# A change to a kernel

A Trainium2 kernel in raw Bass. Each change is traced through the code before it is run; then its result is given, and at the end why.

## The inputs

The reference program's inputs, by name, type and shape:

~~~text
x: float32 [8, 64, 256]
ctx_1024: float32 [8, 1601, 256]
mask_BxS2_bf0: bool [8, 1601]
L0_xattn_Wq: float32 [256, 256]
L0_xattn_bq: float32 [256]
L0_xattn_Wk: float32 [256, 256]
L0_xattn_bk: float32 [256]
L0_xattn_Wv: float32 [256, 256]
L0_xattn_bv: float32 [256]
L0_xattn_Wo: float32 [256, 256]
L0_xattn_bo: float32 [256]
L0_attn_conv_w: float32 [256, 1, 4]
L0_attn_conv_b: float32 [256]
L0_attn_Wd: float32 [256, 256]
L0_attn_bd: float32 [256]
L0_attn_Wb: float32 [16, 256]
L0_attn_Wc: float32 [16, 256]
L0_attn_log_a: float32 [256, 16]
L0_attn_Wg: float32 [256, 256]
L0_attn_bg: float32 [256]
L0_attn_Wo: float32 [256, 256]
L0_attn_bo: float32 [256]
L0_ffn_Wr: float32 [256, 8]
L0_ffn_br: float32 [8]
L0_ffn_W1: float32 [8, 256, 1024]
L0_ffn_b1: float32 [8, 1024]
L0_ffn_W2: float32 [8, 1024, 256]
L0_ffn_b2: float32 [8, 256]
L1_xattn_Wq: float32 [256, 256]
L1_xattn_bq: float32 [256]
L1_xattn_Wk: float32 [256, 256]
L1_xattn_bk: float32 [256]
L1_xattn_Wv: float32 [256, 256]
L1_xattn_bv: float32 [256]
L1_xattn_Wo: float32 [256, 256]
L1_xattn_bo: float32 [256]
L1_xattn_gamma: float32 [256]
L1_xattn_beta: float32 [256]
L1_attn_W_in: float32 [256, 1024]
L1_attn_conv_w: float32 [512, 1, 3]
L1_attn_conv_b: float32 [512]
L1_attn_W_B: float32 [512, 16]
L1_attn_W_C: float32 [512, 16]
L1_attn_A: float32 [16]
L1_attn_D: float32 [512]
L1_attn_W_out: float32 [512, 256]
L1_ffn_Wg: float32 [8, 256]
L1_ffn_W1: float32 [8, 682, 256]
L1_ffn_W2: float32 [8, 682, 256]
L1_ffn_W3: float32 [8, 256, 682]
~~~

## The kernel

This version passes the check below. Parts that the changes do not touch are left out, as marked.

~~~python
from contextlib import ExitStack
import concourse.bass as bass
import numpy as np
from concourse import mybir
B, T, D = 8, 64, 256
S = 1601
TOK = B * T
NT = TOK // 128
NC = D // 128
REST = S - T
KT = 13
KLAST = S - 12 * 128
G = 7
H, HD = 16, 16
N = 16
E = 8
F0 = 1024
F1 = 682
F1C = [128] * 5 + [F1 - 5 * 128]
DI = 512
FMAX = float(np.finfo(np.float32).max)
def _places(sizes):
    at, out = 0, {}
    for name, n in sizes:
        out[name] = (at, n)
        at += n
    return out, at
COLS, NCOLS = _places([
    ("bq0", 2), ("bk0", 2), ("bv0", 2), ("conv0", 8), ("conv0b", 2), ("bd", 2), ("bg", 2),
    ("log_a", 32), ("bq1", 2), ("conv1", 12), ("conv1b", 4), ("D1", 4), ("A1", 1)])
ROWS, NROWS = _places([
    ("bo0", D), ("boa", D), ("bk1", D), ("bv1", D), ("bo1", D), ("gamma", D), ("beta", D), ("br", E)])
CONSTS, NCONSTS = _places([
    ("ident", 128), ("causal", T), ("parity", 2), ("iota", E), ("eps", 1), ("one", 1), ("minus1", 1),
    ("batch", NT * 128), ("state", 2 * N), ("ones", 128)])
W0N = NC * F0 + (F0 // 128) * D + F0 // 128 + NC
W1N = 2 * NC * F1 + 6 * D
NAT = KT * (D + 1)
CTT = NC * S
def perceiver(nc, x, first_ctx, ctx_t, ctx_n, mask, cols, rows, consts, w_x0, w_m0, w_bc0, w_r, w0,
              w_x1, w_in, w_out, w_bc1, w_g1, w1, out):
    f32, bf16, u8, u32 = mybir.dt.float32, mybir.dt.bfloat16, mybir.dt.uint8, mybir.dt.uint32
    i32 = mybir.dt.int32
    ALU, ACT, AX = mybir.AluOpType, mybir.ActivationFunctionType, mybir.AxisListType
    ctx = ExitStack()
    def sb(name, shape, dt=f32):
        return ctx.enter_context(nc.sbuf_tensor(name, shape, dt))
    def sem(name):
        return ctx.enter_context(nc.semaphore(name))
    def spread(ap, axis, n):
        ap = ap.unsqueeze(axis)
        shape = list(ap.shape)
        shape[axis] = n
        return ap.broadcast_to(shape)
    with ctx:
        x_tok = sb("x_tok", [128, NT, D])
        xb = sb("xb", [128, NT, D])
        xn = sb("xn", [128, NT, D])
        xnT = sb("xnT", [128, NC, TOK])
# ... lines 60 to 69 left out
        wr = sb("wr", [128, NC, E])
        wx1 = sb("wx1", [128, 4, NC, D])
        win = sb("win", [128, NC, 2 * DI])
        wout = sb("wout", [128, DI // 128, D])
        wbc1 = sb("wbc1", [128, DI // 128, 2 * N])
        wg1 = sb("wg1", [128, NC, E])
        arena = sb("arena", [128, 2 * W0N + 2 * W1N])
        cT = [arena[:, k * NAT:k * NAT + CTT].rearrange("p (c s) -> p c s", c=NC) for k in range(2)]
        cN = [arena[:, (2 + k) * NAT:(3 + k) * NAT].rearrange("p (k d) -> p k d", d=D + 1) for k in range(2)]
        cT2 = [arena[:, (2 + k) * NAT:(2 + k) * NAT + CTT].rearrange("p (c s) -> p c s", c=NC) for k in range(2)]
        wf0 = [arena[:, k * W0N:(k + 1) * W0N] for k in range(2)]
        wf1 = [arena[:, 2 * W0N + k * W1N:2 * W0N + (k + 1) * W1N] for k in range(2)]
        tail = arena[:, 4 * NAT:4 * NAT + 6 * 512]
        inp = [tail[:, c * 512:(c + 1) * 512] for c in range(NC)]
# ... lines 84 to 87 left out
        def area(at, *shape):
            n = int(np.prod(shape))
            v = work[:, at:at + n]
            names = "abcd"[:len(shape)]
            if len(shape) == 1:
                return v
            return v.rearrange(f"p ({' '.join(names)}) -> p {' '.join(names)}",
                               **{k: s for k, s in zip(names[1:], shape[1:])})
# ... lines 96 to 99 left out
        P = area(6272, NT, 4, 256)
        PT = area(10368, NT, 4, 256)
# ... lines 102 to 129 left out
        m8 = sb("m8", [128, NT, 8])
        i8 = sb("i8", [128, NT, 8], u32)
        topf = sb("topf", [B, 1])
        top = sb("top", [1, B], i32)
        hf = [area(k * 512, 8, T) for k in range(2)]
        hr = [area(1024 + k * 512, 8, T) for k in range(2)]
        yT = area(2048, NC, TOK)
        QT = area(0, NC, TOK)
        z1 = area(1024, NC, TOK)
        e1 = area(2048, NC, TOK)
        GT = area(3072, NC, TOK)
# ... lines 141 to 158 left out
        bank = [ctx.enter_context(nc.psum_tensor(f"bank{i}", [128, 512], f32)) for i in range(8)]
        def C(name, i=0, n=None, p=128):
            a, w = CONSTS[name]
            return cst[0:p, a + i:a + (w if n is None else i + n)]
        def L(name, i=0, n=1, p=128):
            a, _ = COLS[name]
            return col[0:p, a + i:a + i + n]
        def R(name, p=128):
            a, w = ROWS[name]
            return row[0:p, a:a + w]
        ident = C("ident")
        s_in = sem("s_in")
        s_w = sem("s_w")
        s_w2 = sem("s_w2")
        s_ctxT = [sem(f"s_ctxT{k}") for k in range(4)]
        s_sum_act = sem("s_sum_act")
        s_sum_dve = sem("s_sum_dve")
        s_ctxN = [sem(f"s_ctxN{k}") for k in range(2)]
        s_wf0 = [sem(f"s_wf0{k}") for k in range(2)]
        s_wf1 = [sem(f"s_wf1{k}") for k in range(2)]
        s_dve = sem("s_dve")
        s_act = sem("s_act")
# ... lines 181 to 187 left out
        s_x = sem("s_x")
# ... lines 189 to 213 left out
        s_yg, s_proj1 = sem("s_yg"), sem("s_proj1")
        s_ms, s_rt_ps, s_topf, s_topT, s_top = (sem("s_ms"), sem("s_rt_ps"), sem("s_topf"), sem("s_topT"),
                                                sem("s_top"))
        s_h_ps, s_hb, s_hr, s_y_ps, s_y, s_f0T = (sem("s_h_ps"), sem("s_hb"), sem("s_hr"), sem("s_y_ps"),
                                                  sem("s_y"), sem("s_f0T"))
        s_q1_ps, s_z1, s_e1, s_Q1, s_G_ps, s_GT, s_num = (sem("s_q1_ps"), sem("s_z1"), sem("s_e1"), sem("s_Q1"),
                                                          sem("s_G_ps"), sem("s_GT"), sem("s_num"))
        s_aT, s_proj2, s_var1, s_rstd1, s_x3b = (sem("s_aT"), sem("s_proj2"), sem("s_var1"), sem("s_rstd1"),
# ... lines 222 to 231 left out
        ORDER = [7, 6, 5, 4, 3, 2, 1, 0]
        SLOT = [0, 1, 2, 3, 2, 3, 1, 0]
        slots = [cT[0], cT[1], cT2[0], cT2[1]]
        seen = [sum(1 for j in range(i) if SLOT[j] == SLOT[i]) for i in range(8)]
        IN = 16 * 8
        GROUPS = B * G
        @block.sync
        def _(sp):
            def store():
                sp.wait_ge(s_x, 6)
                sp.dma_start(out, x_tok[:]).then_inc(s_out, 16)
                sp.wait_ge(s_out, 16)
            for dst, src in ((x_tok[:], x), (c0T, first_ctx), (wx0[:], w_x0), (cst[:], consts), (col[:], cols),
                             (row[:], rows.broadcast_to([128, NROWS]))):
                sp.dma_start(dst, src).then_inc(s_in, 16)
            for h in range(2):
                sp.dma_start(mask8[64 * h:64 * h + 64, :, :],
                             mask.rearrange("(t h) s -> h t s", h=2)[h].unsqueeze(0).broadcast_to([64, NT, T])
                             ).then_inc(s_in, 16)
            for i, b in enumerate(ORDER):
                if seen[i]:
                    last = max(j for j in range(i) if SLOT[j] == SLOT[i])
                    sp.wait_ge(s_sum_act, last + 1)
                    sp.wait_ge(s_sum_dve, last + 1)
                sp.dma_start(slots[SLOT[i]], ctx_t[b]).then_inc(s_ctxT[SLOT[i]], 16)
                if i == 3:
                    for dst, src in ((wm0[:], w_m0), (wbc0[:], w_bc0)):
                        sp.dma_start(dst, src).then_inc(s_w, 16)
            sp.dma_start(wx1[:], w_x1).then_inc(s_w, 16)
            for k in range(2):
                if k == 0:
                    sp.wait_ge(s_sum_act, 6)
                    sp.wait_ge(s_sum_dve, 6)
                sp.dma_start(cN[k][:, :, 0:D], ctx_n[k]).then_inc(s_ctxN[k], 16)
            for dst, src in ((wr[:], w_r), (win[:], w_in), (wout[:], w_out), (wbc1[:], w_bc1), (wg1[:], w_g1)):
                sp.dma_start(dst, src).then_inc(s_w2, 16)
            with sp.Fori(1, B // 2) as j:
                for k in range(2):
                    sp.wait_ge(s_kp, 2 * G * j + (G * k - G))
                    sp.dma_start(cT[k], ctx_t[bass.ds(2 * j + k, 1)].rearrange("o p c s -> (o p) c s")
                                 ).then_inc(s_ctxT[k], 16)
                    sp.wait_ge(s_kfree, 2 * G * j + (G * k - G + 2))
                    sp.dma_start(cN[k][:, :, 0:D], ctx_n[bass.ds(2 * j + k, 1)].rearrange("o p k d -> (o p) k d")
                                 ).then_inc(s_ctxN[k], 16)
            sp.wait_ge(s_top, 1)
            with sp.Fori(0, B // 2) as j:
                for k in range(2):
                    sp.wait_ge(s_y, 2 * j + (k + 1))
                    e = sp.value_load(top[0:1, bass.ds(2 * j + k, 1)], min_val=0, max_val=E - 1)
                    sp.dma_start(wf0[k], w0[bass.ds(e, 1)].rearrange("o p n -> (o p) n")).then_inc(s_wf0[k], 16)
            for k in range(2):
                sp.dma_start(wf1[k], w1[k]).then_inc(s_wf1[k], 16)
            with sp.Fori(1, E // 2) as j:
                for k in range(2):
                    sp.wait_ge(s_hfree, 12 * j + (6 * k - 4))
                    sp.dma_start(wf1[k], w1[bass.ds(2 * j + k, 1)].rearrange("o p n -> (o p) n")
                                 ).then_inc(s_wf1[k], 16)
            store()
        @block.gpsimd
        def _(pool):
            gp = nc.gpsimd
            gp.memset(vbd[:], 0.0).then_inc(s_vz, 1)
            pool.wait_ge(s_vz, 1)
            gp.memset(vbd[0:64, :, :, 32:33], 1.0).then_inc(s_pool, 1)
            pool.wait_ge(s_pool, 1)
            gp.memset(vbd[64:128, :, :, 33:34], 1.0).then_inc(s_vz, 1)
            pool.wait_ge(s_vz, 2)
            pool.wait_ge(s_in, IN)
            gp.tensor_tensor(xb[:], x_tok[:], spread(R("bo0"), 1, NT), ALU.add).then_inc(s_xb, 1)
            pool.wait_ge(s_x, 1)
            gp.tensor_copy(sel[:], spread(C("state", p=96), 2, 128)).then_inc(s_sel, 1)
            gp.tensor_tensor(xb[:], x_tok[:], spread(R("boa"), 1, NT), ALU.add).then_inc(s_xb, 1)
            gp.memset(ym[:], 0.0).then_inc(s_yadd, 2)
            for m in range(2):
                for c in range(NC):
                    gp.memset(dec[m][c].rearrange("p (b t) -> p b t", t=T)[:, :, 0:1], 0.0).then_inc(s_yadd, 1)
            pool.wait_ge(s_sum_act, 6)
            pool.wait_ge(s_sum_dve, 6)
            for k in range(2):
                gp.memset(cN[k][:, :, D:D + 1], 1.0).then_inc(s_yadd, 1)
            pool.wait_ge(s_yadd, 8)
            with pool.Fori(0, N // 4) as j:
                for k in range(2):
                    for m in range(2):
                        for c in range(NC):
                            n = 4 * j + (2 * k + m)
                            pool.wait_ge(s_ssm, 6 * n + (12 + 5 + c))
                            pool.wait_ge(s_yadd, 2 * n + (8 + c - 1))
                            gp.tensor_tensor(ym[:, c, :], ym[:, c, :], hc[m][c], ALU.add).then_inc(s_yadd, 1)
            pool.wait_ge(s_xn, 4 * NT)
            gp.tensor_tensor(xb[:], xn[:], spread(R("bo1"), 1, NT), ALU.add).then_inc(s_xb, 1)
            gp.tensor_tensor(x_tok[:], x_tok[:], spread(R("beta"), 1, NT), ALU.add).then_inc(s_x3b, 1)
        @block.scalar
        def _(act):
            sa = nc.scalar
            steps = [0]
            def own(ins):
                steps[0] += 1
                ins.then_inc(s_act, 1)
                act.wait_ge(s_act, steps[0])
            def rstd_of(n, s_ready, s_done):
                act.wait_ge(s_ready, n)
                own(sa.activation(lnv[:], mv[:, :, 1], ACT.Ln, bias=C("eps")))
                sa.activation(rstd[:], lnv[:], ACT.Exp, scale=-0.5).then_inc(s_done, 1)
            def xnT_evac(n):
                act.wait_ge(s_xnT_ps, n)
                sa.copy(xnT[:, 0, :], bank[6][:]).then_inc(s_xnT, 1)
            def sums(i):
                b = ORDER[i]
                act.wait_ge(s_ctxT[SLOT[i]], 16 * (seen[i] + 1))
                v = slots[SLOT[i]][:, 0, 0:S]
                sa.activation(v[:, 0:REST], v[:, 0:REST], ACT.Copy, accum_out=csum[:, 0, b:b + 1]).then_inc(s_sum_act, 1)
# ... lines 344 to 374 left out
            act.wait_ge(s_vr, 1)
            sa.copy(vr8[0:B, :], bank[0][0:B, 0:D]).then_inc(s_vr8, 1)
            act.wait_ge(s_oT_ps, 1)
            sa.activation(oT[:, 0, :], bank[6][:], ACT.Identity, bias=L("bv0", 0)).then_inc(s_oT, 1)
            sa.activation(aneg[:], L("log_a", 0, 32), ACT.Exp).then_inc(s_an, 1)
            rstd_of(2, s_var, s_rstd)
            xnT_evac(2)
            for c in range(NC):
# ... lines 383 to 398 left out
                    def decay(m):
                        n = 4 * j + (2 * k + m)
                        for c in range(NC):
                            act.wait_ge(s_ssm, 6 * n + (3 + c))
                            d3 = dec[m][c].rearrange("p (b t) -> p b t", t=T)[:, :, 1:T]
                            dt3 = dt[:, c, :].rearrange("p (b t) -> p b t", t=T)[:, :, 1:T]
                            sa.activation(d3, dt3, ACT.Exp, scale=aneg[:, c, bass.ds(n, 1)]).then_inc(s_decay, 1)
# ... lines 406 to 416 left out
                    for c in range(NC):
                        sa.copy(ktc[:, bass.ds(2 * j + k, 1), c, :].rearrange("p o d -> p (o d)"),
                                bank[2 + 2 * k + c][:, 0:D + 1]).then_inc(s_ktc, 1)
            rstd_of(3, s_var, s_rstd)
            xnT_evac(3)
            with act.Fori(0, B // 2) as j:
                for k in range(2):
                    b = 2 * j + k
                    act.wait_ge(s_hb, b + 1)
                    act.wait_ge(s_y, b + 1)
                    sa.activation(hr[k], hf[k], ACT.Relu).then_inc(s_hr, 1)
            rstd_of(4, s_var, s_rstd)
            xnT_evac(4)
            for c in range(NC):
                act.wait_ge(s_z1, c + 1)
                sa.activation(e1[:, c, :], z1[:, c, :], ACT.Exp, bias=C("minus1")).then_inc(s_e1, 1)
            act.wait_ge(s_G_ps, 1)
            sa.copy(GT[:, 0, :], bank[2][:]).then_inc(s_GT, 1)
            act.wait_ge(s_G_ps, 3)
            sa.copy(sr[0:1, :], bank[4][0:1, :]).then_inc(s_GT, 1)
            rstd_of(1, s_var1, s_rstd1)
            sa.activation(da1[:, 0:1], L("A1", p=N), ACT.Exp).then_inc(s_ea1, 1)
            rstd_of(5, s_var, s_rstd)
            xnT_evac(5)
            for c in range(4):
                act.wait_ge(s_in_ps, 5 + c)
                sa.activation(sres[:, c, :], bank[4 + c][:], ACT.Silu).then_inc(s_res, 1)
            for c in range(4):
                act.wait_ge(s_cv1, c + 1)
                sa.activation(xs1[:, c, :], xc1[:, c, :], ACT.Silu).then_inc(s_xs1, 1)
            rstd_of(6, s_var, s_rstd)
            xnT_evac(6)
            act.wait_ge(s_gd, 1)
            sa.activation(g2[:, :, 1], g2[:, :, 0], ACT.Exp).then_inc(s_ge1, 1)
# ... lines 451 to 458 left out
        def _(dve):
            v = nc.vector
            steps = [0]
            def mark(ins):
                steps[0] += 1
                ins.then_inc(s_dve, 1)
                return steps[0]
            def own(ins):
                dve.wait_ge(s_dve, mark(ins))
            def moments(src, done):
                for t in range(NT):
                    last = mark(v.bn_stats(stats[:, t, :], src[:, t, :]))
                dve.wait_ge(s_dve, last)
                for t in range(NT):
                    ins = v.bn_aggr(mv[:, t, :], stats[:, t, :])
                    if t == NT - 1:
                        ins.then_inc(done, 1)
                    else:
                        mark(ins)
            def normalise(n):
                moments(x_tok, s_var)
                dve.wait_ge(s_rstd, n)
                dve.wait_ge(s_var, n)
                for t in range(NT):
                    v.tensor_scalar(xn[:, t, :], x_tok[:, t, :], mv[:, t, 0:1], rstd[:, t:t + 1],
                                    ALU.subtract, ALU.mult).then_inc(s_xn, 1)
                dve.wait_ge(s_xnT_ps, n)
                v.tensor_copy(xnT[:, 1, :], bank[7][:]).then_inc(s_xnT, 1)
            def sums(i):
                b = ORDER[i]
                dve.wait_ge(s_ctxT[SLOT[i]], 16 * (seen[i] + 1))
                v.reduce_sum(csum[:, 1, b:b + 1], slots[SLOT[i]][:, 1, 0:REST], AX.X).then_inc(s_sum_dve, 1)
# ... lines 491 to 535 left out
            def heads(ap):
                return ap.rearrange("p j (c a) -> p c j a", a=2)
# ... lines 538 to 568 left out
            for t in range(NT):
                dve.wait_ge(s_proj0, t + 1)
                ins = v.tensor_tensor(x_tok[:, t, :], xb[:, t, :], bank[t][:, 0:D], ALU.add)
                if t < NT - 1:
                    mark(ins)
            ins.then_inc(s_x, 1)
            dve.wait_ge(s_x, 1)
            dve.wait_ge(s_dve, steps[0])
            dve.wait_ge(s_an, 1)
            v.tensor_scalar(aneg[:], aneg[:], -1.0, None, ALU.mult).then_inc(s_aneg, 1)
            v.tensor_scalar(g2[:, 0:NC, 0:1], L("bg", 0, 2).unsqueeze(2), -1.0, None, ALU.mult).then_inc(s_aneg, 1)
            mark(v.tensor_scalar(R("bk1"), R("bk1"), 1.0, None, ALU.add))
            normalise(2)
# ... lines 582 to 661 left out
            for t in range(NT):
                dve.wait_ge(s_proj1, t + 1)
                ins = v.tensor_tensor(x_tok[:, t, :], xb[:, t, :], bank[t][:, 0:D], ALU.add)
                if t < NT - 1:
                    mark(ins)
            ins.then_inc(s_x, 1)
            dve.wait_ge(s_x, 2)
            dve.wait_ge(s_dve, steps[0])
            normalise(3)
            dve.wait_ge(s_xnT, 6)
            for c in range(NC):
                v.reduce_sum(msum[:, c, :], xnT[:, c, :].rearrange("p (b t) -> p b t", t=T), AX.X).then_inc(s_ms, 1)
            dve.wait_ge(s_rt_ps, 1)
            own(v.scalar_tensor_tensor(sc[:], bank[0][0:B, 0:E], 1.0 / T, R("br", p=B), ALU.mult, ALU.add))
            own(v.max(m8[0:B, 0, :], sc[:]))
            own(v.max_index(i8[0:B, 0, :], m8[0:B, 0, :], sc[:]))
            v.tensor_copy(topf[:], i8[0:B, 0, 0:1]).then_inc(s_topf, 1)
            dve.wait_ge(s_topT, 1)
            v.tensor_copy(top[:], bank[1][0:1, 0:B]).then_inc(s_top, 1)
            v.memset(yT[:, 0, 0:1], 0.0).then_inc(s_y, 2)
            dve.wait_ge(s_y, 2)
            with dve.Fori(0, B // 2) as j:
                for k in range(2):
                    b = 2 * j + k
                    dve.wait_ge(s_h_ps, b + 1)
                    dve.wait_ge(s_wf0[k], 16 * j + 16)
                    v.tensor_tensor(hf[k], bank[2 + k][:].rearrange("p (f t) -> p f t", t=T),
                                    spread(wf0[k][:, W0N - 10:W0N - 2], 2, T), ALU.add).then_inc(s_hb, 1)
                    dve.wait_ge(s_y_ps, b + 1)
                    v.tensor_tensor(yT[:, :, bass.ds(b * T, T)], bank[4 + k][:, 0:128].rearrange("p (c t) -> p c t", t=T),
                                    spread(wf0[k][:, W0N - 2:W0N], 2, T), ALU.add).then_inc(s_y, 1)
            for t in range(NT):
                dve.wait_ge(s_f0T, t + 1)
                ins = v.tensor_tensor(x_tok[:, t, :], x_tok[:, t, :], bank[t][:, 0:D], ALU.add)
                if t < NT - 1:
                    mark(ins)
            ins.then_inc(s_x, 1)
            dve.wait_ge(s_x, 3)
            dve.wait_ge(s_dve, steps[0])
            normalise(4)
            for c in range(NC):
                dve.wait_ge(s_q1_ps, c + 1)
                v.tensor_scalar(z1[:, c, :], bank[c][:], L("bq1", c), 1.0, ALU.add, ALU.add).then_inc(s_z1, 1)
# ... lines 705 to 735 left out
            dve.wait_ge(s_x3b, 1)
            v.tensor_tensor(x_tok[:], x_tok[:], y1[:], ALU.add).then_inc(s_x, 1)
            dve.wait_ge(s_x, 4)
            dve.wait_ge(s_ea1, 1)
            own(v.tensor_scalar(da1[:, 0:1], da1[:, 0:1], 1.0, None, ALU.add))
            own(v.reciprocal(da1[:, 1:2], da1[:, 0:1]))
            own(v.tensor_copy(dec1[0:N, :], da1[:, 1:2].broadcast_to([N, TOK])))
# ... lines 743 to 762 left out
            for t in range(NT):
                dve.wait_ge(s_proj3, t + 1)
                ins = v.tensor_tensor(x_tok[:, t, :], x_tok[:, t, :], bank[t][:, 0:D], ALU.add)
                if t < NT - 1:
                    mark(ins)
            ins.then_inc(s_x, 1)
            dve.wait_ge(s_x, 5)
            dve.wait_ge(s_dve, steps[0])
            v.memset(hid[0], 0.0).then_inc(s_hid, 2)
            dve.wait_ge(s_hid, 2)
            normalise(6)
            dve.wait_ge(s_lg, 1)
# ... lines 775 to 789 left out
                last = mark(v.tensor_scalar(gt[:, t, :], C("iota"), ixf[:, t, 0:1], g2[:, t, 2:3], ALU.is_equal, ALU.mult))
                last = mark(v.tensor_scalar(gtmp[:, t, :], C("iota"), ixf[:, t, 1:2], g2[:, t, 1:2], ALU.is_equal, ALU.mult))
# ... lines 792 to 795 left out
                def gather(k):
                    for t in range(NT):
                        if t < NT - 1:
                            dve.wait_ge(s_o_ps, 6 * j + (3 * k + t + 1))
                        else:
                            dve.wait_ge(s_hfree, 12 * j + (6 * k + 8))
                        dve.wait_ge(s_ofree, 8 * j + (4 * k + t + 1))
                        v.scalar_tensor_tensor(x_tok[:, t, :], bank[4 + t][:, 0:D], gt[:, t, bass.ds(2 * j + k, 1)],
                                               x_tok[:, t, :], ALU.mult, ALU.add).then_inc(s_ofree, 1)
# ... lines 805 to 815 left out
        def _(pe):
            te = nc.tensor
            mm = te.matmul
            def transposes(n):
                for t in range(NT):
                    pe.wait_ge(s_xn, NT * (n - 1) + t + 1)
                    for c in range(NC):
                        last = te.transpose(bank[6 + c][:, 128 * t:128 * t + 128], xn[:, t, 128 * c:128 * c + 128], ident)
                last.then_inc(s_xnT_ps, 1)
                pe.wait_ge(s_xnT, 2 * n)
            def project(dst, w, moving, m=0):
                for d in range(NC):
                    last = mm(dst, w[:, d, m:m + 128], moving[:, d, :], start=(d == 0), stop=(d == NC - 1))
                return last
            def token_major(dst, src, w, t, n=NC, at=0):
                for d in range(n):
                    last = mm(dst[:, at:at + D], src[:, d, 128 * t:128 * t + 128], w[:, d, :], start=(d == 0), stop=(d == n - 1))
                return last
# ... lines 834 to 892 left out
            pe.wait_ge(s_oT, 2)
            for t in range(NT):
                token_major(bank[t], oT, wx0[:, 3], t).then_inc(s_proj0, 1)
            transposes(2)
            pe.wait_ge(s_w, 16 * 3)
            pe.wait_ge(s_x, 1)
            for c in range(NC):
                project(bank[c][:], wm0[:, 1], xnT, 128 * c).then_inc(s_m0_ps, 1)
            pe.wait_ge(s_xc0, 2)
            for c in range(NC):
# ... lines 903 to 913 left out
                    def broadcast_b(m):
                        n = 4 * j + (2 * k + m)
                        pe.wait_ge(s_ssm, 6 * n + 8)
                        mm(bank[6][:], sel[:, bass.ds(n, 1), :].rearrange("p o m -> p (o m)"), bcs[:],
                           start=True, stop=True).then_inc(s_B, 1)
                    def broadcast_c(m):
                        n = 4 * j + (2 * k + m)
                        pe.wait_ge(s_ssm, 6 * n + 12)
                        mm(bank[7][:], sel[:, bass.ds(n + N, 1), :].rearrange("p o m -> p (o m)"), bcs[:],
                           start=True, stop=True).then_inc(s_C, 1)
# ... lines 924 to 958 left out
            pe.wait_ge(s_yg, 2)
            for t in range(NT):
                token_major(bank[t], ym, wm0[:, 2], t).then_inc(s_proj1, 1)
            transposes(3)
            pe.wait_ge(s_ms, 2)
            pe.wait_ge(s_w2, 16 * 5)
            pe.wait_ge(s_x, 2)
            for d in range(NC):
                last = mm(bank[0][0:B, 0:E], msum[:, d, :], wr[:, d, :], start=(d == 0), stop=(d == 1))
            last.then_inc(s_rt_ps, 1)
            pe.wait_ge(s_topf, 1)
            te.transpose(bank[1][0:1, 0:B], topf[:], C("ident", 0, B, p=B)).then_inc(s_topT, 1)
            with pe.Fori(0, B // 2) as j:
                for k in range(2):
                    b = 2 * j + k
                    fw1 = wf0[k][:, 0:NC * F0].rearrange("p (c f) -> p c f", c=NC)
                    fw2 = wf0[k][:, NC * F0:NC * F0 + 8 * D].rearrange("p (f d) -> p f d", f=8)
                    pe.wait_ge(s_wf0[k], 16 * j + 16)
                    pe.wait_ge(s_y, b + 1)
                    for f in range(8):
                        for d in range(NC):
                            last = mm(bank[2 + k][:, T * f:T * f + T], fw1[:, d, 128 * f:128 * f + 128],
                                      xnT[:, d, bass.ds(b * T, T)], start=(d == 0), stop=(d == 1))
                    last.then_inc(s_h_ps, 1)
                    pe.wait_ge(s_hr, b + 1)
                    for c in range(NC):
                        for f in range(8):
                            last = mm(bank[4 + k][:, T * c:T * c + T], fw2[:, f, 128 * c:128 * c + 128], hr[k][:, f, :],
                                      start=(f == 0), stop=(f == 7))
                    last.then_inc(s_y_ps, 1)
            pe.wait_ge(s_y, 2 + B)
            for t in range(NT):
                for c in range(NC):
                    last = te.transpose(bank[t][:, 128 * c:128 * c + 128], yT[:, c, 128 * t:128 * t + 128], ident)
                last.then_inc(s_f0T, 1)
            transposes(4)
            pe.wait_ge(s_x, 3)
            for c in range(NC):
                project(bank[c][:], wx1[:, 0], xnT, 128 * c).then_inc(s_q1_ps, 1)
            pe.wait_ge(s_Q1, 2)
            pe.wait_ge(s_ktc, 4 + 2 * B)
# ... lines 1000 to 1007 left out
            for c in range(NC):
                for d in range(NC):
                    mm(bank[c][:], wx1[:, 2, d, 128 * c:128 * c + 128], GT[:, d, :], start=(d == 0), stop=False)
                mm(bank[c][:], R("bv1", p=1)[:, 128 * c:128 * c + 128], sr[0:1, :], start=False, stop=True).then_inc(s_num, 1)
            pe.wait_ge(s_aT, 2)
            for t in range(NT):
                token_major(bank[2 + t], aT, wx1[:, 3], t).then_inc(s_proj2, 1)
            transposes(5)
            for m in range(8):
                project(bank[m][:], win, xnT, 128 * m).then_inc(s_in_ps, 1)
            pe.wait_ge(s_xs1, 4)
            pe.wait_ge(s_res, 4)
# ... lines 1020 to 1025 left out
            pe.wait_ge(s_y2, 4)
            for t in range(NT):
                token_major(bank[t], y2, wout, t, 4).then_inc(s_proj3, 1)
            transposes(6)
            for t in range(NT):
                for d in range(NC):
                    last = mm(bank[4][:, E * t:E * t + E], xnT[:, d, 128 * t:128 * t + 128], wg1[:, d, :],
# ... lines 1033 to 1036 left out
                def hidden(q):
                    i, k, f = q % 2, q // 6, q % 6
                    w = F1C[f]
                    if f == 0:
                        pe.wait_ge(s_wf1[k], 16 * j + 16)
                    pe.wait_ge(s_hid, 12 * j + (q + 1))
                    for h in range(2):
                        for d in range(NC):
                            at = (NC * h + d) * F1 + 128 * f
                            last = mm(bank[2 * i + h][0:w, :], wf1[k][:, at:at + w], xnT[:, d, :],
                                      start=(d == 0), stop=(d == 1))
                    last.then_inc(s_h12, 1)
# ... lines 1049 to 1066 left out
_OUT = ((128, NT, D), "float32")
def kernel(**inputs):
# ... lines 1069 to 1074 left out
    def feature_rows(w, n):
        return w.reshape(n, 128, -1).transpose(1, 0, 2)
    def columns(v):
        return v.reshape(-1, 128).T
    ctx = np.concatenate([a["ctx_1024"][:, T:], a["ctx_1024"][:, :T]], axis=1)
    ctx_t = ctx.transpose(0, 2, 1).reshape(B, NC, 128, S).transpose(0, 2, 1, 3)
    ctx_n = np.zeros((B, KT * 128, D), np.float32)
    ctx_n[:, :S] = ctx
    ctx_n = ctx_n.reshape(B, KT, 128, D).transpose(0, 2, 1, 3)
# ... lines 1084 to 1086 left out
    cols = {
        "bq0": columns(a["L0_xattn_bq"]), "bk0": columns(a["L0_xattn_bk"]), "bv0": columns(a["L0_xattn_bv"]),
        "conv0": feature_rows(a["L0_attn_conv_w"].reshape(D, 4), 2).reshape(128, 8),
        "conv0b": columns(a["L0_attn_conv_b"]), "bd": columns(a["L0_attn_bd"]), "bg": columns(a["L0_attn_bg"]),
        "log_a": feature_rows(a["L0_attn_log_a"], 2).reshape(128, 32), "bq1": columns(a["L1_xattn_bq"]),
        "conv1": feature_rows(a["L1_attn_conv_w"].reshape(DI, 3), 4).reshape(128, 12),
        "conv1b": columns(a["L1_attn_conv_b"]), "D1": columns(a["L1_attn_D"]), "A1": a1}
    rows = {"bo0": a["L0_xattn_bo"], "boa": a["L0_attn_bo"], "bk1": a["L1_xattn_bk"], "bv1": a["L1_xattn_bv"],
            "bo1": a["L1_xattn_bo"], "gamma": a["L1_xattn_gamma"], "beta": a["L1_xattn_beta"], "br": a["L0_ffn_br"]}
    p = np.arange(128)
    batch = np.zeros((128, NT, 128), np.float32)
# ... lines 1098 to 1101 left out
    consts = {
# ... lines 1103 to 1105 left out
        "iota": np.tile(np.arange(E, dtype=np.float32), (128, 1)),
# ... lines 1107 to 1109 left out
    def three(*names):
        return np.stack([feature_rows(a[n].T, 2) for n in names], 1)
    w0 = np.concatenate([
        a["L0_ffn_W1"].reshape(E, NC, 128, F0).transpose(0, 2, 1, 3).reshape(E, 128, -1),
        a["L0_ffn_W2"].reshape(E, 8, 128, D).transpose(0, 2, 1, 3).reshape(E, 128, -1),
        a["L0_ffn_b1"].reshape(E, 8, 128).transpose(0, 2, 1),
        a["L0_ffn_b2"].reshape(E, NC, 128).transpose(0, 2, 1)], 2)
    w3 = np.zeros((E, 6 * 128, D), np.float32)
    w3[:, :F1] = a["L1_ffn_W3"].transpose(0, 2, 1)
    w1 = np.concatenate(
        [a[n].transpose(0, 2, 1).reshape(E, NC, 128, F1).transpose(0, 2, 1, 3).reshape(E, 128, -1)
         for n in ("L1_ffn_W1", "L1_ffn_W2")] + [w3.reshape(E, 6, 128, D).transpose(0, 2, 1, 3).reshape(E, 128, -1)], 2)
    arrays = {
# ... lines 1123 to 1129 left out
        "w_m0": three("L0_attn_Wd", "L0_attn_Wg", "L0_attn_Wo"),
        "w_bc0": feature_rows(np.concatenate([a["L0_attn_Wb"], a["L0_attn_Wc"]], 0).T, 2),
        "w_r": feature_rows(a["L0_ffn_Wr"], 2), "w0": w0,
        "w_x1": three("L1_xattn_Wq", "L1_xattn_Wk", "L1_xattn_Wv", "L1_xattn_Wo"),
        "w_in": feature_rows(a["L1_attn_W_in"], 2), "w_out": feature_rows(a["L1_attn_W_out"], 4),
        "w_bc1": feature_rows(np.concatenate([a["L1_attn_W_B"], a["L1_attn_W_C"]], 1), 4),
        "w_g1": feature_rows(a["L1_ffn_Wg"].T, 2), "w1": w1}
    nc = bacc.Bacc("TRN2", target_bir_lowering=False, num_devices=1)
    fed, args = {}, []
    for name, v in arrays.items():
        v = np.ascontiguousarray(v)
        fed[f"in_{name}"] = v
        args.append(nc.dram_tensor(f"in_{name}", v.shape, mybir.dt.from_np(v.dtype), kind="ExternalInput").ap())
    shape, dtype = _OUT
    out = nc.dram_tensor("out", shape, mybir.dt.from_np(np.dtype(dtype)), kind="ExternalOutput").ap()
# ... lines 1145 to 1148 left out
~~~

## The check

Each version is built for the chip and then run in the instruction-level simulator with its race detector on. The run must end, and the outputs must be finite and agree with the reference within bounds. A version can fail by a data race, a semaphore race, a deadlock, NaN or inf, wrong values, a read of memory that it has not written, or a refusal by the build. The simulator fills memory that was never written with NaN and refuses most reads of bytes that still belong to an earlier tile.

## Change 1, to the kernel above

~~~diff
--- before.py
+++ after.py
@@ -2,6 +2,7 @@
 import concourse.bass as bass
 import numpy as np
 from concourse import mybir
+STAGES = 6
 B, T, D = 8, 64, 256
 S = 1601
 TOK = B * T
@@ -33,11 +34,11 @@
 CONSTS, NCONSTS = _places([
     ("ident", 128), ("causal", T), ("parity", 2), ("iota", E), ("eps", 1), ("one", 1), ("minus1", 1),
     ("batch", NT * 128), ("state", 2 * N), ("ones", 128)])
-W0N = NC * F0 + (F0 // 128) * D + F0 // 128 + NC
+W0N = NC * F0 + (F0 // 128) * D + F0 // 128
 W1N = 2 * NC * F1 + 6 * D
 NAT = KT * (D + 1)
 CTT = NC * S
-def perceiver(nc, x, first_ctx, ctx_t, ctx_n, mask, cols, rows, consts, w_x0, w_m0, w_bc0, w_r, w0,
+def perceiver(nc, x, first_ctx, ctx_t, ctx_n, mask, cols, rows, consts, w_x0, w_m0, w_bc0, w_r, w0, b_f0,
               w_x1, w_in, w_out, w_bc1, w_g1, w1, out):
     f32, bf16, u8, u32 = mybir.dt.float32, mybir.dt.bfloat16, mybir.dt.uint8, mybir.dt.uint32
     i32 = mybir.dt.int32
@@ -77,7 +78,7 @@
         cT = [arena[:, k * NAT:k * NAT + CTT].rearrange("p (c s) -> p c s", c=NC) for k in range(2)]
         cN = [arena[:, (2 + k) * NAT:(3 + k) * NAT].rearrange("p (k d) -> p k d", d=D + 1) for k in range(2)]
         cT2 = [arena[:, (2 + k) * NAT:(2 + k) * NAT + CTT].rearrange("p (c s) -> p c s", c=NC) for k in range(2)]
-        wf0 = [arena[:, k * W0N:(k + 1) * W0N] for k in range(2)]
+        wf0 = [arena[:, k * W0N:(k + 1) * W0N] for k in range(4)]
         wf1 = [arena[:, 2 * W0N + k * W1N:2 * W0N + (k + 1) * W1N] for k in range(2)]
         tail = arena[:, 4 * NAT:4 * NAT + 6 * 512]
         inp = [tail[:, c * 512:(c + 1) * 512] for c in range(NC)]
@@ -130,10 +131,13 @@
         m8 = sb("m8", [128, NT, 8])
         i8 = sb("i8", [128, NT, 8], u32)
         topf = sb("topf", [B, 1])
+        hot = sb("hot", [B, E])
         top = sb("top", [1, B], i32)
-        hf = [area(k * 512, 8, T) for k in range(2)]
-        hr = [area(1024 + k * 512, 8, T) for k in range(2)]
-        yT = area(2048, NC, TOK)
+        b2t = sb("b2t", [E, D])
+        hf = [area(k * F0, F0) for k in range(2)]
+        hb = [area(2048 + k * F0, 8, 128) for k in range(2)]
+        hr = [area(4096 + k * F0, 8, 128) for k in range(2)]
+        hott = area(6144, TOK)
         QT = area(0, NC, TOK)
         z1 = area(1024, NC, TOK)
         e1 = area(2048, NC, TOK)
@@ -174,7 +178,8 @@
         s_sum_act = sem("s_sum_act")
         s_sum_dve = sem("s_sum_dve")
         s_ctxN = [sem(f"s_ctxN{k}") for k in range(2)]
-        s_wf0 = [sem(f"s_wf0{k}") for k in range(2)]
+        s_wa0 = [sem(f"s_wa0{k}") for k in range(4)]
+        s_wb0 = [sem(f"s_wb0{k}") for k in range(4)]
         s_wf1 = [sem(f"s_wf1{k}") for k in range(2)]
         s_dve = sem("s_dve")
         s_act = sem("s_act")
@@ -214,8 +219,9 @@
         s_yg, s_proj1 = sem("s_yg"), sem("s_proj1")
         s_ms, s_rt_ps, s_topf, s_topT, s_top = (sem("s_ms"), sem("s_rt_ps"), sem("s_topf"), sem("s_topT"),
                                                 sem("s_top"))
-        s_h_ps, s_hb, s_hr, s_y_ps, s_y, s_f0T = (sem("s_h_ps"), sem("s_hb"), sem("s_hr"), sem("s_y_ps"),
-                                                  sem("s_y"), sem("s_f0T"))
+        s_hot, s_hot_ps, s_hott = sem("s_hot"), sem("s_hot_ps"), sem("s_hott")
+        s_h_ps, s_hf0, s_hf1, s_hT_ps, s_hb, s_hr, s_y_ps = (sem("s_h_ps"), sem("s_hf0"), sem("s_hf1"), sem("s_hT_ps"), sem("s_hb"),
+                                                     sem("s_hr"), sem("s_y_ps"))
         s_q1_ps, s_z1, s_e1, s_Q1, s_G_ps, s_GT, s_num = (sem("s_q1_ps"), sem("s_z1"), sem("s_e1"), sem("s_Q1"),
                                                           sem("s_G_ps"), sem("s_GT"), sem("s_num"))
         s_aT, s_proj2, s_var1, s_rstd1, s_x3b = (sem("s_aT"), sem("s_proj2"), sem("s_var1"), sem("s_rstd1"),
@@ -238,7 +244,7 @@
         @block.sync
         def _(sp):
             def store():
-                sp.wait_ge(s_x, 6)
+                sp.wait_ge(s_x, STAGES)
                 sp.dma_start(out, x_tok[:]).then_inc(s_out, 16)
                 sp.wait_ge(s_out, 16)
             for dst, src in ((x_tok[:], x), (c0T, first_ctx), (wx0[:], w_x0), (cst[:], consts), (col[:], cols),
@@ -258,12 +264,14 @@
                     for dst, src in ((wm0[:], w_m0), (wbc0[:], w_bc0)):
                         sp.dma_start(dst, src).then_inc(s_w, 16)
             sp.dma_start(wx1[:], w_x1).then_inc(s_w, 16)
+            if STAGES < 2:
+                return store()
             for k in range(2):
                 if k == 0:
                     sp.wait_ge(s_sum_act, 6)
                     sp.wait_ge(s_sum_dve, 6)
                 sp.dma_start(cN[k][:, :, 0:D], ctx_n[k]).then_inc(s_ctxN[k], 16)
-            for dst, src in ((wr[:], w_r), (win[:], w_in), (wout[:], w_out), (wbc1[:], w_bc1), (wg1[:], w_g1)):
+            for dst, src in ((wr[:], w_r), (b2t[:], b_f0), (win[:], w_in), (wout[:], w_out), (wbc1[:], w_bc1), (wg1[:], w_g1)):
                 sp.dma_start(dst, src).then_inc(s_w2, 16)
             with sp.Fori(1, B // 2) as j:
                 for k in range(2):
@@ -273,12 +281,21 @@
                     sp.wait_ge(s_kfree, 2 * G * j + (G * k - G + 2))
                     sp.dma_start(cN[k][:, :, 0:D], ctx_n[bass.ds(2 * j + k, 1)].rearrange("o p k d -> (o p) k d")
                                  ).then_inc(s_ctxN[k], 16)
+            if STAGES < 3:
+                return store()
             sp.wait_ge(s_top, 1)
-            with sp.Fori(0, B // 2) as j:
-                for k in range(2):
-                    sp.wait_ge(s_y, 2 * j + (k + 1))
-                    e = sp.value_load(top[0:1, bass.ds(2 * j + k, 1)], min_val=0, max_val=E - 1)
-                    sp.dma_start(wf0[k], w0[bass.ds(e, 1)].rearrange("o p n -> (o p) n")).then_inc(s_wf0[k], 16)
+            for t in range(NT):
+                chosen = [sp.value_load(top[0:1, 2 * t + h:2 * t + h + 1], min_val=0, max_val=E - 1) for h in range(2)]
+                for part, (lo, hi) in enumerate(((0, NC * F0), (NC * F0, W0N))):
+                    if t >= 2:
+                        sp.wait_ge((s_h_ps, s_y_ps)[part], (2 * (t - 1), t - 1)[part])
+                    for h, e in enumerate(chosen):
+                        k = (2 * t + h) % 4
+                        sp.dma_start(wf0[k][:, lo:hi], w0[bass.ds(e, 1), :, lo:hi].rearrange("o p n -> (o p) n")
+                                     ).then_inc((s_wa0, s_wb0)[part][k], 16)
+            if STAGES < 6:
+                return store()
+            sp.wait_ge(s_y_ps, NT)
             for k in range(2):
                 sp.dma_start(wf1[k], w1[k]).then_inc(s_wf1[k], 16)
             with sp.Fori(1, E // 2) as j:
@@ -298,6 +315,8 @@
             pool.wait_ge(s_vz, 2)
             pool.wait_ge(s_in, IN)
             gp.tensor_tensor(xb[:], x_tok[:], spread(R("bo0"), 1, NT), ALU.add).then_inc(s_xb, 1)
+            if STAGES < 2:
+                return
             pool.wait_ge(s_x, 1)
             gp.tensor_copy(sel[:], spread(C("state", p=96), 2, 128)).then_inc(s_sel, 1)
             gp.tensor_tensor(xb[:], x_tok[:], spread(R("boa"), 1, NT), ALU.add).then_inc(s_xb, 1)
@@ -318,6 +337,8 @@
                             pool.wait_ge(s_ssm, 6 * n + (12 + 5 + c))
                             pool.wait_ge(s_yadd, 2 * n + (8 + c - 1))
                             gp.tensor_tensor(ym[:, c, :], ym[:, c, :], hc[m][c], ALU.add).then_inc(s_yadd, 1)
+            if STAGES < 4:
+                return
             pool.wait_ge(s_xn, 4 * NT)
             gp.tensor_tensor(xb[:], xn[:], spread(R("bo1"), 1, NT), ALU.add).then_inc(s_xb, 1)
             gp.tensor_tensor(x_tok[:], x_tok[:], spread(R("beta"), 1, NT), ALU.add).then_inc(s_x3b, 1)
@@ -376,6 +397,8 @@
             sa.copy(vr8[0:B, :], bank[0][0:B, 0:D]).then_inc(s_vr8, 1)
             act.wait_ge(s_oT_ps, 1)
             sa.activation(oT[:, 0, :], bank[6][:], ACT.Identity, bias=L("bv0", 0)).then_inc(s_oT, 1)
+            if STAGES < 2:
+                return
             sa.activation(aneg[:], L("log_a", 0, 32), ACT.Exp).then_inc(s_an, 1)
             rstd_of(2, s_var, s_rstd)
             xnT_evac(2)
@@ -417,14 +440,23 @@
                     for c in range(NC):
                         sa.copy(ktc[:, bass.ds(2 * j + k, 1), c, :].rearrange("p o d -> p (o d)"),
                                 bank[2 + 2 * k + c][:, 0:D + 1]).then_inc(s_ktc, 1)
+            if STAGES < 3:
+                return
             rstd_of(3, s_var, s_rstd)
             xnT_evac(3)
-            with act.Fori(0, B // 2) as j:
-                for k in range(2):
-                    b = 2 * j + k
-                    act.wait_ge(s_hb, b + 1)
-                    act.wait_ge(s_y, b + 1)
-                    sa.activation(hr[k], hf[k], ACT.Relu).then_inc(s_hr, 1)
+            act.wait_ge(s_hot_ps, 1)
+            sa.copy(hott[0:E, :], bank[2][0:E, :]).then_inc(s_hott, 1)
+            for t in range(NT + 1):
+                if t < NT:
+                    act.wait_ge(s_h_ps, 2 * t + 1)
+                    sa.copy(hf[t % 2][:, 0:512], bank[2 * (t % 2)][:]).then_inc(s_hf0, 1)
+                if t:
+                    for i in range(2):
+                        act.wait_ge(s_hb, 4 * (t - 1) + 2 * i + 2)
+                        sa.activation(hr[(t - 1) % 2][:, 4 * i:4 * i + 4, :], hb[(t - 1) % 2][:, 4 * i:4 * i + 4, :],
+                                      ACT.Relu).then_inc(s_hr, 1)
+            if STAGES < 4:
+                return
             rstd_of(4, s_var, s_rstd)
             xnT_evac(4)
             for c in range(NC):
@@ -435,6 +467,8 @@
             act.wait_ge(s_G_ps, 3)
             sa.copy(sr[0:1, :], bank[4][0:1, :]).then_inc(s_GT, 1)
             rstd_of(1, s_var1, s_rstd1)
+            if STAGES < 5:
+                return
             sa.activation(da1[:, 0:1], L("A1", p=N), ACT.Exp).then_inc(s_ea1, 1)
             rstd_of(5, s_var, s_rstd)
             xnT_evac(5)
@@ -444,6 +478,8 @@
             for c in range(4):
                 act.wait_ge(s_cv1, c + 1)
                 sa.activation(xs1[:, c, :], xc1[:, c, :], ACT.Silu).then_inc(s_xs1, 1)
+            if STAGES < 6:
+                return
             rstd_of(6, s_var, s_rstd)
             xnT_evac(6)
             act.wait_ge(s_gd, 1)
@@ -574,6 +610,8 @@
             ins.then_inc(s_x, 1)
             dve.wait_ge(s_x, 1)
             dve.wait_ge(s_dve, steps[0])
+            if STAGES < 2:
+                return
             dve.wait_ge(s_an, 1)
             v.tensor_scalar(aneg[:], aneg[:], -1.0, None, ALU.mult).then_inc(s_aneg, 1)
             v.tensor_scalar(g2[:, 0:NC, 0:1], L("bg", 0, 2).unsqueeze(2), -1.0, None, ALU.mult).then_inc(s_aneg, 1)
@@ -667,6 +705,8 @@
             ins.then_inc(s_x, 1)
             dve.wait_ge(s_x, 2)
             dve.wait_ge(s_dve, steps[0])
+            if STAGES < 3:
+                return
             normalise(3)
             dve.wait_ge(s_xnT, 6)
             for c in range(NC):
@@ -678,26 +718,31 @@
             v.tensor_copy(topf[:], i8[0:B, 0, 0:1]).then_inc(s_topf, 1)
             dve.wait_ge(s_topT, 1)
             v.tensor_copy(top[:], bank[1][0:1, 0:B]).then_inc(s_top, 1)
-            v.memset(yT[:, 0, 0:1], 0.0).then_inc(s_y, 2)
-            dve.wait_ge(s_y, 2)
-            with dve.Fori(0, B // 2) as j:
-                for k in range(2):
-                    b = 2 * j + k
-                    dve.wait_ge(s_h_ps, b + 1)
-                    dve.wait_ge(s_wf0[k], 16 * j + 16)
-                    v.tensor_tensor(hf[k], bank[2 + k][:].rearrange("p (f t) -> p f t", t=T),
-                                    spread(wf0[k][:, W0N - 10:W0N - 2], 2, T), ALU.add).then_inc(s_hb, 1)
-                    dve.wait_ge(s_y_ps, b + 1)
-                    v.tensor_tensor(yT[:, :, bass.ds(b * T, T)], bank[4 + k][:, 0:128].rearrange("p (c t) -> p c t", t=T),
-                                    spread(wf0[k][:, W0N - 2:W0N], 2, T), ALU.add).then_inc(s_y, 1)
-            for t in range(NT):
-                dve.wait_ge(s_f0T, t + 1)
-                ins = v.tensor_tensor(x_tok[:, t, :], x_tok[:, t, :], bank[t][:, 0:D], ALU.add)
-                if t < NT - 1:
-                    mark(ins)
+            dve.wait_ge(s_topf, 1)
+            v.tensor_scalar(hot[:], C("iota", p=B), topf[:], None, ALU.is_equal).then_inc(s_hot, 1)
+            for t in range(NT + 1):
+                if t < NT:
+                    dve.wait_ge(s_h_ps, 2 * t + 2)
+                    v.tensor_copy(hf[t % 2][:, 512:F0], bank[2 * (t % 2) + 1][:]).then_inc(s_hf1, 1)
+                if t:
+                    q = t - 1
+                    dve.wait_ge(s_hT_ps, t)
+                    for i in range(2):
+                        for h in range(2):
+                            k = (2 * q + h) % 4
+                            dve.wait_ge(s_wb0[k], 16 * (q // 2 + 1))
+                            v.tensor_tensor(hb[q % 2][:, 4 * i:4 * i + 4, T * h:T * h + T],
+                                            bank[4 + i][:].rearrange("p (f t) -> p f t", t=128)[:, :, T * h:T * h + T],
+                                            spread(wf0[k][:, W0N - 8 + 4 * i:W0N - 4 + 4 * i], 2, T), ALU.add).then_inc(s_hb, 1)
+                    dve.wait_ge(s_y_ps, t)
+                    ins = v.tensor_tensor(x_tok[:, q, :], x_tok[:, q, :], bank[6 + q % 2][:, 0:D], ALU.add)
+                    if q < NT - 1:
+                        mark(ins)
             ins.then_inc(s_x, 1)
             dve.wait_ge(s_x, 3)
             dve.wait_ge(s_dve, steps[0])
+            if STAGES < 4:
+                return
             normalise(4)
             for c in range(NC):
                 dve.wait_ge(s_q1_ps, c + 1)
@@ -736,6 +781,8 @@
             dve.wait_ge(s_x3b, 1)
             v.tensor_tensor(x_tok[:], x_tok[:], y1[:], ALU.add).then_inc(s_x, 1)
             dve.wait_ge(s_x, 4)
+            if STAGES < 5:
+                return
             dve.wait_ge(s_ea1, 1)
             own(v.tensor_scalar(da1[:, 0:1], da1[:, 0:1], 1.0, None, ALU.add))
             own(v.reciprocal(da1[:, 1:2], da1[:, 0:1]))
@@ -768,6 +815,8 @@
             ins.then_inc(s_x, 1)
             dve.wait_ge(s_x, 5)
             dve.wait_ge(s_dve, steps[0])
+            if STAGES < 6:
+                return
             v.memset(hid[0], 0.0).then_inc(s_hid, 2)
             dve.wait_ge(s_hid, 2)
             normalise(6)
@@ -893,6 +942,8 @@
             pe.wait_ge(s_oT, 2)
             for t in range(NT):
                 token_major(bank[t], oT, wx0[:, 3], t).then_inc(s_proj0, 1)
+            if STAGES < 2:
+                return
             transposes(2)
             pe.wait_ge(s_w, 16 * 3)
             pe.wait_ge(s_x, 1)
@@ -959,38 +1010,59 @@
             pe.wait_ge(s_yg, 2)
             for t in range(NT):
                 token_major(bank[t], ym, wm0[:, 2], t).then_inc(s_proj1, 1)
+            if STAGES < 3:
+                return
             transposes(3)
             pe.wait_ge(s_ms, 2)
-            pe.wait_ge(s_w2, 16 * 5)
+            pe.wait_ge(s_w2, 16 * 6)
             pe.wait_ge(s_x, 2)
             for d in range(NC):
                 last = mm(bank[0][0:B, 0:E], msum[:, d, :], wr[:, d, :], start=(d == 0), stop=(d == 1))
             last.then_inc(s_rt_ps, 1)
             pe.wait_ge(s_topf, 1)
             te.transpose(bank[1][0:1, 0:B], topf[:], C("ident", 0, B, p=B)).then_inc(s_topT, 1)
-            with pe.Fori(0, B // 2) as j:
-                for k in range(2):
-                    b = 2 * j + k
-                    fw1 = wf0[k][:, 0:NC * F0].rearrange("p (c f) -> p c f", c=NC)
-                    fw2 = wf0[k][:, NC * F0:NC * F0 + 8 * D].rearrange("p (f d) -> p f d", f=8)
-                    pe.wait_ge(s_wf0[k], 16 * j + 16)
-                    pe.wait_ge(s_y, b + 1)
-                    for f in range(8):
+            pe.wait_ge(s_hot, 1)
+            mm(bank[2][0:E, :], hot[:], C("batch", p=B), start=True, stop=True).then_inc(s_hot_ps, 1)
+            pe.wait_ge(s_hott, 1)
+            def hidden0(t):
+                for i in range(2):
+                    for h in range(2):
+                        b = 2 * t + h
+                        k = b % 4
+                        if i == 0:
+                            pe.wait_ge(s_wa0[k], 16 * (b // 4 + 1))
+                        if t >= 2:
+                            pe.wait_ge((s_hf0, s_hf1)[i], t - 1)
                         for d in range(NC):
-                            last = mm(bank[2 + k][:, T * f:T * f + T], fw1[:, d, 128 * f:128 * f + 128],
-                                      xnT[:, d, bass.ds(b * T, T)], start=(d == 0), stop=(d == 1))
+                            at = F0 * d + 512 * i
+                            last = mm(bank[2 * (t % 2) + i][64 * h:64 * h + 64, :], xnT[:, d, T * b:T * b + T],
+                                      wf0[k][:, at:at + 512], start=(d == 0), stop=(d == 1))
                     last.then_inc(s_h_ps, 1)
-                    pe.wait_ge(s_hr, b + 1)
-                    for c in range(NC):
-                        for f in range(8):
-                            last = mm(bank[4 + k][:, T * c:T * c + T], fw2[:, f, 128 * c:128 * c + 128], hr[k][:, f, :],
-                                      start=(f == 0), stop=(f == 7))
-                    last.then_inc(s_y_ps, 1)
-            pe.wait_ge(s_y, 2 + B)
-            for t in range(NT):
-                for c in range(NC):
-                    last = te.transpose(bank[t][:, 128 * c:128 * c + 128], yT[:, c, 128 * t:128 * t + 128], ident)
-                last.then_inc(s_f0T, 1)
+            hidden0(0)
+            for t in range(NT):
+                if t < NT - 1:
+                    hidden0(t + 1)
+                pe.wait_ge(s_hf0, t + 1)
+                pe.wait_ge(s_hf1, t + 1)
+                if t:
+                    pe.wait_ge(s_hb, 4 * t)
+                for f in range(8):
+                    last = te.transpose(bank[4 + f // 4][:, 128 * (f % 4):128 * (f % 4) + 128],
+                                        hf[t % 2][:, 128 * f:128 * f + 128], ident)
+                last.then_inc(s_hT_ps, 1)
+                mm(bank[6 + t % 2][:, 0:D], hott[0:E, 128 * t:128 * t + 128], b2t[:], start=True, stop=False)
+                for i in range(2):
+                    pe.wait_ge(s_hr, 2 * t + i + 1)
+                    for h in range(2):
+                        k = (2 * t + h) % 4
+                        pe.wait_ge(s_wb0[k], 16 * (t // 2 + 1))
+                        for f in range(4 * i, 4 * i + 4):
+                            at = NC * F0 + D * f
+                            last = mm(bank[6 + t % 2][64 * h:64 * h + 64, 0:D], hr[t % 2][:, f, T * h:T * h + T],
+                                      wf0[k][:, at:at + D], start=False, stop=(f == 7))
+                last.then_inc(s_y_ps, 1)
+            if STAGES < 4:
+                return
             transposes(4)
             pe.wait_ge(s_x, 3)
             for c in range(NC):
@@ -1012,6 +1084,8 @@
             pe.wait_ge(s_aT, 2)
             for t in range(NT):
                 token_major(bank[2 + t], aT, wx1[:, 3], t).then_inc(s_proj2, 1)
+            if STAGES < 5:
+                return
             transposes(5)
             for m in range(8):
                 project(bank[m][:], win, xnT, 128 * m).then_inc(s_in_ps, 1)
@@ -1026,6 +1100,8 @@
             pe.wait_ge(s_y2, 4)
             for t in range(NT):
                 token_major(bank[t], y2, wout, t, 4).then_inc(s_proj3, 1)
+            if STAGES < 6:
+                return
             transposes(6)
             for t in range(NT):
                 for d in range(NC):
@@ -1112,8 +1188,7 @@
     w0 = np.concatenate([
         a["L0_ffn_W1"].reshape(E, NC, 128, F0).transpose(0, 2, 1, 3).reshape(E, 128, -1),
         a["L0_ffn_W2"].reshape(E, 8, 128, D).transpose(0, 2, 1, 3).reshape(E, 128, -1),
-        a["L0_ffn_b1"].reshape(E, 8, 128).transpose(0, 2, 1),
-        a["L0_ffn_b2"].reshape(E, NC, 128).transpose(0, 2, 1)], 2)
+        a["L0_ffn_b1"].reshape(E, 8, 128).transpose(0, 2, 1)], 2)
     w3 = np.zeros((E, 6 * 128, D), np.float32)
     w3[:, :F1] = a["L1_ffn_W3"].transpose(0, 2, 1)
     w1 = np.concatenate(
@@ -1130,6 +1205,7 @@
         "w_m0": three("L0_attn_Wd", "L0_attn_Wg", "L0_attn_Wo"),
         "w_bc0": feature_rows(np.concatenate([a["L0_attn_Wb"], a["L0_attn_Wc"]], 0).T, 2),
         "w_r": feature_rows(a["L0_ffn_Wr"], 2), "w0": w0,
+        "b_f0": a["L0_ffn_b2"],
         "w_x1": three("L1_xattn_Wq", "L1_xattn_Wk", "L1_xattn_Wv", "L1_xattn_Wo"),
         "w_in": feature_rows(a["L1_attn_W_in"], 2), "w_out": feature_rows(a["L1_attn_W_out"], 4),
         "w_bc1": feature_rows(np.concatenate([a["L1_attn_W_B"], a["L1_attn_W_C"]], 1), 4),
~~~

### Trace

1. The diff, in order.
 - `STAGES = 6`, with early returns in every engine block.
 - `W0N` loses `NC`. `wf0` grows from two to four arena slices. `perceiver` gains `b_f0`.
 - New tensors `hot` and `b2t`. `hf`, `hb`, `hr`, `hott` occupy work 0 to 6656. `yT` goes.
 - Semaphores `s_wa0[4]`, `s_wb0[4]`, `s_hot`, `s_hot_ps`, `s_hott`, `s_hf0`, `s_hf1`, `s_hT_ps` come. `s_wf0`, `s_y`, `s_f0T` go.
 - sync: six loads on `s_w2`, expert weights loaded in two parts per slot, and a wait before `wf1`.
 - scalar: the `hott` copy, half of each `hf` evacuation, and Relu in halves.
 - vector: `hot`, the other half of `hf`, bias into `hb`, and the residual add from banks 6 and 7.
 - tensor: one-hot matmul in bank 2, `hidden0` in banks 0 to 3, transposes in banks 4 and 5, output in banks 6 and 7.
 - Host: `w0` drops b2, and `b_f0` is fed.

2. Stage returns. All guards test `STAGES < 2..6`; with 6 none fires. `store` waits for `s_x` at 6 as before.

3. Arguments. The dict order `"w0"`, `"b_f0"`, `"w_x1"` matches the new signature. `b_f0` is [8, 256], as is `b2t`. `hot` and `b2t` add about 1 KiB per partition; the full space total cannot be formed.

4. Arena bounds. `W0N` = 2048 + 2048 + 8 = 4104 and `W1N` = 2728 + 1536 = 4264, so the arena is 16736 floats. `wf0[3]` is 12312:16416, inside it. Does it overwrite something live? It covers part of `cN[1]` (10023:13364) and of `tail` (13364:16436). The first load follows `sp.wait_ge(s_top, 1)`. That increment follows `s_topT`, and PE issued that transpose after its context matmuls and the `ym` projection. The Trainium skill's TensorE page says matmuls start and complete in program order, so the `cN` reads are over. `inp` belongs to the layer-0 mixer, which ended before `s_x` reached 2. The other `tail` names are in left-out lines.

5. Slot reuse by sync. For t=2 the slots are 0 and 1, last used by t=0. Part 0 waits `s_h_ps` >= 2, and `hidden0(0)` gives exactly 2. Part 1 waits `s_y_ps` >= 1, after the second layer of t=0. For t=3 the values are 4 and 2, with slots 2 and 3. DVE also reads the b1 bytes of part 1. Those adds raise `s_hb`, Relu waits for it, PE waits `s_hr`, then `s_y_ps` rises. That read is covered.

6. DMA counts. Each `s_wa0[k]` takes 16 at b=k and 16 at b=k+4. Waits are `16 * (b // 4 + 1)`: 16, then 32. Can the second DMA help meet a wait for 16? It is issued only after PE used the first load. For `s_wb0`, the DVE and PE waits for 16 both precede the `s_y_ps` value that releases the reload. No mixing.

7. `wf1[0]` starts at 8208, over `wf0[2]`. `sp.wait_ge(s_y_ps, NT)` puts its load after all four pairs are consumed, bias reads included.

8. Router and one-hot. `hot` compares iota [8, 8] with `topf` [8, 1], after `dve.wait_ge(s_topf, 1)`. `mm(bank[2][0:E, :], hot[:], C("batch", p=B))` contracts over 8 batches into [8, 512]. The fill of `batch` is left out; its name and width fit a batch-to-token indicator. Bank 2 was last read by the residual add, closed by `pe.wait_ge(s_x, 2)`. ACT copies to `hott`, and PE waits `s_hott` before bank 2 is rewritten by `hidden0(1)`. Bank 1 is still read by the `top` copy: could `hidden0(0)` overtake it? Its first matmul waits `s_wa0[0]`, whose DMA was issued after `s_top`. Bank 0's router read ended before `topf`.

9. `b2t` is one of the six loads on `s_w2`, and PE waits `16 * 6`, the full total, before using it or `wr`.

10. `hidden0` layout. lhsT is xnT [128, 64], rhs is W1 [128, 512], output is a bank at partitions 64h to 64h+63. `at = F0 * d + 512 * i` matches the host order (c, f). Does the h=1 `start` destroy h=0? The PSUM page confines the clear to the quadrants written, and 0-63 and 64-127 are different quadrants. `s_h_ps` rises once per i, after both h: ACT waits 2t+1, DVE 2t+2, so each reads a finished bank.

11. Rewriting banks 0 to 3. At t=2, i=0 waits `s_hf0` >= 1 and i=1 waits `s_hf1` >= 1, the evacuations of t=0. At t=3 both need 2. `hf[t % 2]` is rewritten after `hidden0(t)`, which PE issues after the transposes of t-2, so PE order covers it.

12. Transposes. Eight [128, 128] fp32 blocks fill banks 4 and 5. At t=1 PE waits `s_hb` >= 4, all adds of t=0; at t=3 it waits 12. At t=0 the older reader is ACT's `ktc` copies, which precede its `s_hf0` increment in ACT's FIFO. DVE's adds come after `s_hT_ps`. Bias columns are W0N-8:W0N-4 and W0N-4:W0N, matching the 8 columns now at the end of `w0`.

13. Relu. ACT waits 4q + 2i + 2. The DVE loop is i outside, h inside, so 2 increments finish i=0 and 4 finish i=1. Is `hb[q % 2]` overwritten early? DVE at q needs `s_hT_ps` q+1. PE gets there after `s_hr` 2q, so Relu q-1 and older are finished. `hr` reuse at q follows PE's matmuls of q-1 by the same chain.

14. Output accumulation. The bias matmul has `start=True` over 128 partitions and D columns and sets the bits. The 16 `start=False` matmuls then add in the two halves. Banks 6 and 7 receive no other write meanwhile; their `xnT` evacuations closed at `s_xnT` 6. W2 at `NC * F0 + D * f` matches the host. At t=2 bank 6 is rewritten: is DVE's add for q=0 over? PE waited `s_hf1` >= 3, issued on DVE after that add. The skill calls this queue strict FIFO. Router matmul bank reuse after `s_x` relies on the same completion order, since earlier adds raise only `s_dve`.

15. Deadlock by hand. PE runs `hidden0(0)` and `hidden0(1)`, then needs hf0=1 and hf1=1. ACT at t=0 gives hf0, at t=1 needs h_ps 3, already produced, then waits hb. DVE at t=1 has h_ps 4 and hT_ps 1 and adds 4; Relu gives 2; PE gives y_ps 1; DVE proceeds. PE at t=1 issues `hidden0(2)`, whose load needed only h_ps 2. At t=2 `hidden0(3)` needs a load queued behind t=2 part 1, which needs y_ps 1, already there. At t=3 there is no further hidden call; ACT and DVE run t=4 for q=3. Everything drains.

16. End of the stage. `ins` at t=4 is the add for q=3 and raises `s_x` to 3. `transposes(4)` follows `s_xn` of `normalise(4)`, hence after the bank 6 and 7 reads. `z1`, `e1` and `GT` overwrite `hf` and `hb` after their readers finished.

17. Work area. The stage used 0:3072 before and now uses 0:6656; `hott` crosses the start of `P` at 6272. `P` is layer-0 attention data, dead here. Whether a left-out area, such as one for `ktc`, lies between 3072 and 6656 and must survive to layer 1 cannot be seen. `GT` taking 3072:4096 before the last use of `ktc` rules that part out only.

18. Weighing. No printed line yields a fault. The riskiest accesses are the loads of `wf0[2]` and `wf0[3]` over former context and mixer memory, closed by `sp.wait_ge(s_top, 1)`, and the bank 6/7 rewrite, closed by `pe.wait_ge(s_hf1, t + 1)`. What remains is the left-out placement of long-lived areas. The forecast is a pass.

Verdict before the run: it passes the check (chance of passing: 80 in 100).

### Result

The version passed the check.

## Why change 1 passed

A near version failed with a semaphore race:

~~~text
SemaphoreRace: Activation (I-674) increments semaphore 183:s_hf from 2 to 3 and is not ordered after PE (I-1899)'s wait for it >= 2, which can be met by DVE (I-1253) (incremented it to 2) and also by this update: on hardware the wait may pass after either.
~~~

From that version to this one (the hunks that bear on the fault; 5 others are left out):

~~~diff
--- before.py
+++ after.py
@@ -220,5 +221,5 @@
                                                 sem("s_top"))
         s_hot, s_hot_ps, s_hott = sem("s_hot"), sem("s_hot_ps"), sem("s_hott")
-        s_h_ps, s_hf, s_hT_ps, s_hb, s_hr, s_y_ps = (sem("s_h_ps"), sem("s_hf"), sem("s_hT_ps"), sem("s_hb"),
+        s_h_ps, s_hf0, s_hf1, s_hT_ps, s_hb, s_hr, s_y_ps = (sem("s_h_ps"), sem("s_hf0"), sem("s_hf1"), sem("s_hT_ps"), sem("s_hb"),
                                                      sem("s_hr"), sem("s_y_ps"))
         s_q1_ps, s_z1, s_e1, s_Q1, s_G_ps, s_GT, s_num = (sem("s_q1_ps"), sem("s_z1"), sem("s_e1"), sem("s_Q1"),
@@ -444,5 +450,5 @@
                 if t < NT:
                     act.wait_ge(s_h_ps, 2 * t + 1)
-                    sa.copy(hf[t % 2][:, 0:512], bank[2 * (t % 2)][:]).then_inc(s_hf, 1)
+                    sa.copy(hf[t % 2][:, 0:512], bank[2 * (t % 2)][:]).then_inc(s_hf0, 1)
                 if t:
                     for i in range(2):
@@ -718,5 +724,5 @@
                 if t < NT:
                     dve.wait_ge(s_h_ps, 2 * t + 2)
-                    v.tensor_copy(hf[t % 2][:, 512:F0], bank[2 * (t % 2) + 1][:]).then_inc(s_hf, 1)
+                    v.tensor_copy(hf[t % 2][:, 512:F0], bank[2 * (t % 2) + 1][:]).then_inc(s_hf1, 1)
                 if t:
                     q = t - 1
@@ -1024,7 +1031,7 @@
                         k = b % 4
                         if i == 0:
-                            pe.wait_ge(s_wf0[k], 16 * (b // 4 + 1))
+                            pe.wait_ge(s_wa0[k], 16 * (b // 4 + 1))
                         if t >= 2:
-                            pe.wait_ge(s_hf, 2 * (t - 1))
+                            pe.wait_ge((s_hf0, s_hf1)[i], t - 1)
                         for d in range(NC):
                             at = F0 * d + 512 * i
@@ -1036,5 +1043,6 @@
                 if t < NT - 1:
                     hidden0(t + 1)
-                pe.wait_ge(s_hf, 2 * t + 2)
+                pe.wait_ge(s_hf0, t + 1)
+                pe.wait_ge(s_hf1, t + 1)
                 if t:
                     pe.wait_ge(s_hb, 4 * t)
~~~

The handover of `hf` to the tensor engine could break most easily, because two engines fill it: ACT copies columns 0:512 and DVE copies 512:F0. In the near version both raised `s_hf`, and PE waited `pe.wait_ge(s_hf, 2 * t + 2)`, which is 2 at t=0.

PE has already issued `hidden0(1)` by then. Its first half raises `s_h_ps` to 3, so ACT may make its t=1 copy while DVE has not finished its t=0 copy. Two ACT increments could then meet the 2, and the transposes would read an `hf[0]` whose second half is not written.

The message names DVE's increment to 2 and ACT's from 2 to 3 against a PE wait for 2. The t=0 wait is likely the one meant. `hidden0(2)` also waits for 2, and the id does not tell them apart.

The passing version gives each engine its own semaphore. ACT raises only `s_hf0` and DVE only `s_hf1`. PE waits `pe.wait_ge(s_hf0, t + 1)` and `pe.wait_ge(s_hf1, t + 1)`, and reuses banks on `(s_hf0, s_hf1)[i]`. Each count then has one source in queue order.

The rule, that a wait must not be meetable by an unordered other increment, comes from the message. Stale data on a chip was not run.

The trace in hindsight. The forecast was right. Steps 11 and 15 came nearest to the deciding place. They used "both need 2" and "needs hf0=1 and hf1=1", with separate counts. No step asked which engines raise each semaphore, or whether ACT at t=1 could stand in for DVE at t=0, so the risk was closed without being named. 

Steps 4, 8 and 17 rested on left-out lines: the context matmuls and the users of `tail`, the fill of `batch`, and the work areas between 3072 and 6656. The pass settles these doubts for the simulator only.

To carry over. When two engines each fill part of a buffer and raise one semaphore, check whether the faster engine's next-trip increment can meet the consumer's wait in place of the slower engine's.
